# A change to a kernel

A Trainium2 kernel in raw Bass. Each change is traced through the code before it is run; then its result is given, and at the end why.

## The inputs

From the reference program:

~~~python
kernel_name = 'mk_macaron_d2_jaxref_r8_58c84e'
~~~

The reference program's inputs, by name, type and shape:

~~~text
L0_attn_x: float32 [32, 256, 128]
L0_attn_W_qkv: float32 [384, 128]
L0_attn_b_qkv: float32 [384]
L0_ffn_router_w: float32 [128, 8]
L0_ffn_w1: float32 [8, 128, 512]
L0_ffn_b1: float32 [8, 512]
L0_ffn_w2: float32 [8, 512, 128]
L0_ffn_b2: float32 [8, 128]
L0_ffn_gamma: float32 [8, 128]
L0_ffn_beta: float32 [8, 128]
L1_attn_w_q: float32 [128, 1024]
L1_attn_w_k: float32 [128, 1024]
L1_attn_w_v: float32 [128, 1024]
L1_attn_w_o: float32 [1024, 128]
L1_attn_rel_bias_table: float32 [32, 16]
L1_ffn_w_gate: float32 [352, 128]
L1_ffn_w_up: float32 [352, 128]
L1_ffn_w_down: float32 [128, 352]
~~~

## The kernel

This version passes the check below. Parts that the changes do not touch are left out, as marked.

~~~python
from contextlib import ExitStack
import numpy as np
import concourse.bass as bass
import concourse.mybir as mybir
F32 = mybir.dt.float32
F16 = mybir.dt.float16
I32 = mybir.dt.int32
U32 = mybir.dt.uint32
ALU = mybir.AluOpType
ACT = mybir.ActivationFunctionType
AX = mybir.AxisListType
P = 128
D = 128
SEQ = 256
# ... lines 15 to 19 left out
GN = GT * P
SEQ_TILES = SEQ // P
GROUP_SEQS = GN // SEQ
# ... lines 23 to 66 left out
class LayerNorm:
# ... lines 68 to 91 left out
    def raw(self, v, first, count, x_res):
        for r in range(count):
            t = bass.ds(first + r, 1)
# ... lines 95 to 99 left out
def loop_groups(eng, first, last, body):
    if last > first:
        with eng.Fori(first, last) as i:
# ... lines 103 to 105 left out
def loop_and_peel(eng, before, behind, body):
    for i in range(before):
        body(i)
    loop_groups(eng, before, GROUPS - behind, body)
    for i in range(GROUPS - behind, GROUPS):
        body(i)
def decay_attention(nc, name, x_res, ident, wqkv_dram, bqk_dram, bv_dram, decay_dram, combine):
    with ExitStack() as stack:
# ... lines 114 to 123 left out
        sT = m.sb("sT", [P, GROUP_SEQS, 3 * P])
# ... lines 125 to 132 left out
        s_ps = [m.ps(f"s_ps{b}", [P, 512]) for b in range(GROUP_SEQS)]
# ... lines 134 to 152 left out
        def _(v):
# ... lines 154 to 165 left out
            def body(i):
                chain.restart()
                for b in range(GROUP_SEQS):
                    v.wait_ge(s_done, i * GROUP_SEQS + (b + 1))
# ... lines 170 to 185 left out
        def _(act):
# ... lines 187 to 202 left out
            def body(i):
                if there(i, 1):
                    act.wait_ge(s_done, (i + 1) * GROUP_SEQS)
# ... lines 206 to 221 left out
        def _(pe):
# ... lines 223 to 238 left out
            def scores(i):
                pe.wait_ge(q_ready, i + 1)
                pe.wait_ge(k_ready, i + 1)
                for b in range(GROUP_SEQS):
# ... lines 243 to 246 left out
            def outputs(i):
                pe.wait_ge(v_ready, i + 1)
                pe.wait_ge(o_free, i + 1)
                for b in range(GROUP_SEQS):
                    pe.wait_ge(s_ready, i * GROUP_SEQS + (b + 1))
# ... lines 252 to 309 left out
def route_tokens(nc, name, x_res, ident, a, w, dram_rows, scattered):
    with ExitStack() as stack:
# ... lines 312 to 318 left out
        before = m.sb("before", [P, P], F16)
# ... lines 320 to 373 left out
        def _(sp):
# ... lines 375 to 377 left out
            sp.dma_start(before_f32[:], a["before"]).then_inc(loaded, 16)
# ... lines 379 to 392 left out
        def _(v):
            chain = Chain(v, link)
            def statistics(i, first):
                ln.statistics_part(v, chain, lambda r: x_res[:, i * STEP + r, :], 0)
                if not first:
# ... lines 398 to 470 left out
            v.tensor_copy(before[:], before_f32[:]).then_inc(before_ready, 1)
# ... lines 472 to 479 left out
        def _(act):
# ... lines 481 to 489 left out
            def turned(i):
                for half in range(2):
                    act.wait_ge(z_turned, i * 2 + (half + 1))
                    act.activation(zT[:, half * GN:(half + 1) * GN], t_ps[half][:], ACT.Copy).then_inc(zT_ready, 1)
# ... lines 494 to 508 left out
        def _(pe):
            def turn_and_route(j, s):
                i = j * 2 + s
                pe.wait_ge(z_ready, i + 1)
                for half in range(2):
                    for r in range(GT):
                        ins = pe.transpose(t_ps[half][:, r * P:(r + 1) * P], z[s][:, half * GT + r, :], ident[:])
                    ins.then_inc(z_turned, 1)
                for half in range(2):
                    pe.wait_ge(zT_ready, i * 2 + (half + 1))
                    for r in range(half * GT, (half + 1) * GT):
                        ins = pe.matmul(r_ps[:, r, :], zT[:, r * P:(r + 1) * P], router[:], start=True, stop=True)
                ins.then_inc(logits_done, 1)
            def count_before(i):
                pe.wait_ge(both_ready, i + 1)
                for r in range(STEP):
                    for q in range(r):
                        pe.matmul(f_ps[:, r, :], ones[:], both[:, q, :], start=(q == 0), stop=False)
                    pe.matmul(f_ps[:, r, :], before[:], both[:, r, :], start=(r == 0), stop=True)
# ... lines 528 to 550 left out
def run_experts(nc, name, ident, w, dram_rows, dram_results):
    with ExitStack() as stack:
# ... lines 553 to 576 left out
        def set_pairs(eng, pair, first=1):
            for j in range(first):
                pair(j)
            loop_groups(eng, first, SETS // 2 - 1, pair)
# ... lines 581 to 622 left out
        def _(pe):
# ... lines 624 to 630 left out
            def up(n, b):
                e = expert(pe, n, b)
                pe.wait_ge(low_ready, n * SET + (b + 1))
                for half in range(HALVES):
                    if not (first_set(n) and b == 0):
                        pe.wait_ge(h_ready, (n * SET + b) * HALVES + (half + 1 - HALVES))
                    for q in range(2):
                        c = half * 2 + q
                        high = w["w1_high"][:, bass.ds(e, 1), c, :].rearrange("p e f -> p (e f)")
                        low = w["w1_low"][:, bass.ds(e, 1), c, :].rearrange("p e f -> p (e f)")
                        pe.matmul(h_ps[half][:, q, :], high, zT_high[:, b, :], start=True, stop=False)
                        pe.matmul(h_ps[half][:, q, :], high, zT_low[:, b, :], start=False, stop=False)
                        ins = pe.matmul(h_ps[half][:, q, :], low, zT_high[:, b, :], start=False, stop=True)
# ... lines 644 to 672 left out
        def _(act):
# ... lines 674 to 678 left out
            def hidden(n, b):
                e = expert(act, n, b)
                for half in range(HALVES):
                    act.wait_ge(h_done, (n * SET + b) * HALVES + (half + 1))
                    for q in range(2):
                        c = half * 2 + q
                        ins = act.activation(hT[:, b, c, :], h_ps[half][:, q, :], ACT.Gelu, scale=1.0 / (EXPERT_Z_SCALE * W1_SCALE),
# ... lines 686 to 703 left out
        def _(v):
# ... lines 705 to 719 left out
            def statistics(first, last):
                for part in range(first, last):
# ... lines 722 to 909 left out
def fp4_ffn(nc, name, x_res, ident, w_up_gate, w_down, ln, raw_there, out_dram):
    with ExitStack() as stack:
# ... lines 912 to 947 left out
        def _(v):
# ... lines 949 to 966 left out
            def body(i):
                chain.restart()
                hidden(i, (0, 1))
                if there(i, -2):
                    add_output(i - 2)
# ... lines 972 to 984 left out
            def add_output(i):
                v.wait_ge(o_done, i + 1)
                xg = x_res[:, bass.ds(i * GT, GT), :]
                v.scalar_tensor_tensor(xg, o_ps[:], 0.5, xg, ALU.mult, ALU.add).then_inc(o_free, 1)
# ... lines 989 to 1000 left out
            add_output(GROUPS - 2)
            add_output(GROUPS - 1)
# ... lines 1003 to 1110 left out
HEADS = 16
D_HEAD = 64
BUCKETS = 32
MAX_DISTANCE = 128
HUGE = float(np.finfo(np.float32).max)
QUAD = 4
QUADS = HEADS // QUAD
# ... lines 1118 to 1127 left out
UNITS = GROUP_SEQS * QUAD
GROUP_UNITS = QUADS * UNITS
# ... lines 1130 to 1162 left out
def combine_and_prepare(nc, name, x_res, ident, bias, w_up_gate, w_down, norms, combine, a):
    with ExitStack() as stack:
        m = Memory(nc, stack, name)
        weights = Fp4Weights(m, w_up_gate, w_down, ident, a)
        position = PositionBias(nc, m, bias, a)
        link = m.sem("link")
        if combine:
            combine.allocate(m)
        block = stack.enter_context(nc.Block())
        @block.sync
        def _(sp):
            position.load(sp)
            weights.load(sp)
            position.skew(sp)
        @block.tensor
        def _(pe):
            position.pick(pe)
            weights.turn(pe)
        @block.scalar
        def _(act):
            position.keep(act)
            position.turn_round(act)
            weights.keep(act)
        @block.gpsimd
        def _(pool):
            if combine:
                combine.gather_all(pool)
        @block.vector
        def _(v):
            chain = Chain(v, link)
            def complete(i):
                combine.add(v, i)
                norms.raw(v, i * GT, GT, x_res)
            def complete_groups(first, last):
                loop_groups(v, first, last, complete)
            weights.zero(v)
            chain.restart()
            if combine:
                complete(0)
                complete_groups(1, GROUPS // 2)
            weights.quantise(v, chain)
            if combine:
                complete_groups(GROUPS // 2, GROUPS)
def bias_attention(nc, name, x_res, ident, bias, norms, a):
    with ExitStack() as stack:
        m = Memory(nc, stack, name)
        wqT = m.sb("wqT", [P, HEADS // 2, D])
        wkT = m.sb("wkT", [P, HEADS // 2, D])
        wv = m.sb("wv", [P, HEADS * D_HEAD])
        wo = m.sb("wo", [P, HEADS // 2, D])
        a_high = m.sb("a_high", [P, HEADS, D], F16)
        a_low = m.sb("a_low", [P, HEADS, D], F16)
        wv_high = m.sb("wv_high", [P, HEADS * D_HEAD], F16)
        wv_low = m.sb("wv_low", [P, HEADS * D_HEAD], F16)
        wo_high = m.sb("wo_high", [P, HEADS // 2, D], F16)
        wo_low = m.sb("wo_low", [P, HEADS // 2, D], F16)
        z = m.sb("z", [P, GT, D])
        zT = m.sb("zT", [P, 2, GN], F16)
        keyT = m.sb("keyT", [P, 2, GN], F16)
        gT = [m.sb(f"gT{b}", [P, 2, QUAD, GN], F16) for b in range(2)]
        val = [m.sb(f"val{b}", [P, GT, QUAD_W]) for b in range(2)]
        neg = [m.sb(f"neg{b}", [P, SEQ_TILES, SEQ]) for b in range(2)]
        neg_max = [m.sb(f"neg_max{b}", [P, SEQ_TILES]) for b in range(2)]
        prob = [m.sb(f"prob{b}", [P, SEQ_TILES, SEQ]) for b in range(PROBS)]
        total = [m.sb(f"total{b}", [P, SEQ_TILES]) for b in range(PROBS)]
        inverse = [m.sb(f"inverse{b}", [P, SEQ_TILES]) for b in range(PROBS)]
        probT = [m.sb(f"probT{b}", [P, SEQ_TILES, SEQ]) for b in range(2)]
        ctxT_high = m.sb("ctxT_high", [P, QUAD_CHUNKS, SEQ], F16)
        ctxT_low = m.sb("ctxT_low", [P, QUAD_CHUNKS, SEQ], F16)
        ln = LayerNorm(m, GT, 1e-5)
        s_ps = [m.ps(f"s_ps{b}", [P, SEQ_TILES, SEQ]) for b in range(2)]
        t_ps = [m.ps(f"t_ps{b}", [P, SEQ_TILES, SEQ]) for b in range(2)]
        c_ps = [m.ps(f"c_ps{b}", [P, QUAD_CHUNKS, SEQ]) for b in range(2)]
        act_ps = m.ps("act_ps", [P, 512])
        dve_ps = m.ps("dve_ps", [P, 512])
        loaded, link = m.sem("loaded"), m.sem("link")
        z_ready, act_done, act_taken = m.sem("z_ready"), m.sem("act_done"), m.sem("act_taken")
        dve_done, dve_taken = m.sem("dve_done"), m.sem("dve_taken")
        s_done, max_ready, prob_ready = m.sem("s_done"), m.sem("max_ready"), m.sem("prob_ready")
        turned, probT_ready_act, probT_ready_dve = m.sem("turned"), m.sem("probT_ready_act"), m.sem("probT_ready_dve")
        exp_ready, inverse_ready = m.sem("exp_ready"), m.sem("inverse_ready")
        c_done, ctx_high, ctx_ready = m.sem("c_done"), m.sem("ctx_high"), m.sem("ctx_ready")
        a_done, a_kept, wv_kept, wo_kept = m.sem("a_done"), m.sem("a_kept"), m.sem("wv_kept"), m.sem("wo_kept")
# ... lines 1246 to 1252 stand in the diff
            return i * ACT_USES + (ACT_LEAD + g * QUAD + n + (1 if g == QUADS - 1 else 0))
        def z_use(i):
            return i * ACT_USES + (ACT_LEAD + (QUADS - 1) * QUAD)
# ... lines 1256 to 1263 stand in the diff
            if g > 0:
                return g_use(i, g - 1, n) + 1
# ... lines 1266 to 1273 stand in the diff
            first = n // 2 * 2 * QUAD + n % 2
            return slice(first, n // 2 * 2 * QUAD + 2 * QUAD, 2)
        def a_bank(n):
            return (s_ps + t_ps)[n][:].rearrange("p t (h d) -> p (t h) d", d=D)
        def quad_of(k):
            return k // UNITS
        def unit_behind(i, k, n):
            return (i, k + n) if k + n < GROUP_UNITS else (i + 1, k + n - GROUP_UNITS)
        def unit_before(i, k, n):
            if k >= n:
                return (i, k - n)
            return None if first_group(i) else (i - 1, k - n + GROUP_UNITS)
        def follows(i, g):
            return (i, g + 1) if g + 1 < QUADS else (i + 1, 0)
        def early(i, k, n):
            return isinstance(i, int) and i * GROUP_UNITS + k < n
        @block.sync
        def _(sp):
            sp.dma_start(wqT[:], a["wqT"]).then_inc(loaded, 16)
            sp.dma_start(wkT[:], a["wkT"]).then_inc(loaded, 16)
            sp.dma_start(wv[:], a["wv"]).then_inc(loaded, 16)
            sp.dma_start(wo[:], a["wo"]).then_inc(loaded, 16)
        @block.vector
        def _(v):
            chain = Chain(v, link)
            def norm_statistics(i, part):
                ln.statistics_part(v, chain, lambda r: x_res[:, i * GT + r, :], part)
            def norm_apply(i):
                ln.normalise(v, lambda r: z[:, r, :], lambda r: x_res[:, i * GT + r, :]).then_inc(z_ready, 1)
            def statistics_behind(i, number):
                v.wait_ge(dve_taken, number + 1)
                v.sem_inc(max_begun, 1)
                norms.raw(v, i * GT, GT, x_res)
            def biased_max(i, k):
                h = quad_of(k) * QUAD + k % QUAD
                v.wait_ge(s_done, i * GROUP_UNITS + (k + 1))
                if not early(i, k, 2):
                    v.wait_ge(exp_ready, i * GROUP_UNITS + (k - 1))
                v.sem_inc(max_begun, 1)
                for t in range(SEQ_TILES):
                    ins = v.tensor_tensor_reduce(neg[k % 2][:, t, :], s_ps[k % 2][:, t, :], bias[:, t, h, :], -1.0 / SCORE_SCALE, HUGE,
                                                 ALU.add, ALU.min, neg_max[k % 2][:, t:t + 1])
                ins.then_inc(max_ready, 1)
            def invert(i, k):
                v.wait_ge(exp_ready, i * GROUP_UNITS + (k + 1))
                v.reciprocal(inverse[k % PROBS][:], total[k % PROBS][:]).then_inc(inverse_ready, 1)
            def keep_probT(i, k):
                v.wait_ge(turned, i * GROUP_UNITS + (k + 1))
                v.tensor_copy(probT[k % 2][:], t_ps[k % 2][:]).then_inc(probT_ready_dve, 1)
            def keep_v(i, g, half, number):
                v.wait_ge(dve_done, number + 1)
                v.tensor_scalar(val[g % 2][:, 2 * half:2 * half + 2, :], dve_ps[:].rearrange("p (t n) -> p t n", t=2),
                                1.0 / (Z_SCALE * V_SCALE), None, ALU.mult).then_inc(dve_taken, 1)
            def keep_low_z(i):
                v.wait_ge(high_ready, g_number(i, 0))
                v.scalar_tensor_tensor(zT[:, 1, :], act_ps[:], Z_SCALE, zT[:, 0, :], ALU.mult, ALU.subtract)\
                    .then_inc(act_taken, 1)
            def keep_low_g(i, g, n):
                v.wait_ge(high_ready, g_number(i, g * QUAD + n + 1))
                v.scalar_tensor_tensor(gT[g % 2][:, 1, n, :], act_ps[:], G_SCALE / (Z_SCALE * A_SCALE), gT[g % 2][:, 0, n, :],
                                       ALU.mult, ALU.subtract).then_inc(act_taken, 1)
            def keep_keys(i):
                v.wait_ge(s_done, i * GROUP_UNITS + 1)
                v.tensor_copy(keyT[:], zT[:]).then_inc(key_ready, 1)
            def add_output(i, b, number):
                v.wait_ge(dve_done, number + 1)
                xs = x_res[:, bass.ds(i * GT + b * SEQ_TILES, SEQ_TILES), :]
                v.scalar_tensor_tensor(xs, dve_ps[:, 0:SEQ_TILES * D].rearrange("p (t d) -> p t d", d=D),
                                       1.0 / (CTX_SCALE * O_SCALE), xs, ALU.mult, ALU.add).then_inc(dve_taken, 1)
            def keep_low_ctx(i, blk):
                v.wait_ge(ctx_high, i * (GROUP_UNITS // QUAD) + (blk + 1))
                v.scalar_tensor_tensor(ctxT_low[:], c_ps[blk % 2][:], CTX_SCALE, ctxT_high[:], ALU.mult, ALU.subtract)\
                    .then_inc(ctx_ready, 1)
            def body(i, first, ahead):
                chain.restart()
                for k in range(GROUP_UNITS):
                    g, j = quad_of(k), k % UNITS
                    has_next = g + 1 < QUADS or ahead
                    if k + 1 < GROUP_UNITS or ahead:
                        invert(*unit_behind(i, k, 1))
                    if g == QUADS - 1 and j == 0 and ahead:
                        keep_low_z(i + 1)
                    if j == 3 and not (first and g == 0):
                        keep_low_ctx(*((i, 2 * g - 1) if g > 0 else (i - 1, 2 * QUADS - 1)))
                    if j == 7:
                        keep_low_ctx(i, 2 * g)
                    if k + 3 < GROUP_UNITS or ahead:
                        biased_max(*unit_behind(i, k, 3))
                    if j - 1 in G_SLOTS and has_next:
                        keep_low_g(*follows(i, g), G_SLOTS.index(j - 1))
                    before = unit_before(i, k, 1)
                    if k % 2 == 0 and before:
# ... lines 1366 to 1380 stand in the diff
                        norm_apply(i + 1)
            chain.restart()
            for part in range(ln.PARTS):
                norm_statistics(0, part)
            norm_apply(0)
            v.wait_ge(loaded, 64)
            v.tensor_scalar(wv_high[:], wv[:], V_SCALE, None, ALU.mult).then_inc(wv_kept, 1)
            v.wait_ge(wv_kept, 1)
            v.scalar_tensor_tensor(wv_low[:], wv[:], V_SCALE, wv_high[:], ALU.mult, ALU.subtract).then_inc(wv_kept, 1)
            v.tensor_scalar(wo_high[:], wo[:], O_SCALE, None, ALU.mult).then_inc(wo_kept, 1)
            v.wait_ge(wo_kept, 1)
            v.scalar_tensor_tensor(wo_low[:], wo[:], O_SCALE, wo_high[:], ALU.mult, ALU.subtract).then_inc(wo_kept, 1)
            for n in range(QUADS):
                v.wait_ge(a_kept, 2 * n + 1)
                v.scalar_tensor_tensor(a_low[:, a_heads(n), :], a_bank(n), A_SCALE, a_high[:, a_heads(n), :], ALU.mult, ALU.subtract).then_inc(a_kept, 1)
            keep_low_z(0)
            for n in range(QUAD):
                keep_low_g(0, 0, n)
            for half in range(2):
                keep_v(0, 0, half, half)
            for k in range(3):
                biased_max(0, k)
            invert(0, 0)
            body(0, True, True)
            loop_groups(v, 1, GROUPS - 1, lambda i: body(i, False, True))
# ... lines 1406 to 1415 stand in the diff
                act.wait_ge(max_ready, i * GROUP_UNITS + (k + 1))
                if not early(i, k, PROBS):
                    act.wait_ge(turned, i * GROUP_UNITS + (k - PROBS + 1))
                for t in range(SEQ_TILES):
                    ins = act.activation(prob[k % PROBS][:, t, :], neg[k % 2][:, t, :], ACT.Exp, bias=neg_max[k % 2][:, t:t + 1],
                                         scale=-1.0, accum_out=total[k % PROBS][:, t:t + 1])
                ins.then_inc(exp_ready, 1)
            def keep_probT(i, k):
                act.wait_ge(turned, i * GROUP_UNITS + (k + 1))
                act.activation(probT[k % 2][:], t_ps[k % 2][:], ACT.Copy).then_inc(probT_ready_act, 1)
            def take_high_ctx(i, blk):
                act.wait_ge(c_done, i * (GROUP_UNITS // QUAD) + (blk + 1))
                act.activation(ctxT_high[:], c_ps[blk % 2][:], ACT.Copy, scale=CTX_SCALE).then_inc(ctx_high, 1)
            def take_high_z(number):
                act.wait_ge(act_done, number + 1)
                act.activation(zT[:, 0, :], act_ps[:], ACT.Copy, scale=Z_SCALE).then_inc(high_ready, 1)
            def take_high_g(g, n, number):
                act.wait_ge(act_done, number + 1)
                act.activation(gT[g % 2][:, 0, n, :], act_ps[:], ACT.Copy, scale=G_SCALE / (Z_SCALE * A_SCALE))\
                    .then_inc(high_ready, 1)
            def body(i, first, ahead):
                for k in range(GROUP_UNITS):
                    g, j = quad_of(k), k % UNITS
                    has_next = g + 1 < QUADS or ahead
                    if g == QUADS - 1 and j == 0 and ahead:
                        take_high_z(z_use(i))
                    if j - 1 in G_SLOTS and has_next:
                        n = G_SLOTS.index(j - 1)
                        take_high_g((g + 1) % QUADS, n, g_use(i, g, n))
                    before = unit_before(i, k, 1)
                    if k % 2 and before:
                        keep_probT(*before)
                    if j == 2 and not (first and g == 0):
                        take_high_ctx(*((i, 2 * g - 1) if g > 0 else (i - 1, 2 * QUADS - 1)))
                    if j == 6:
                        take_high_ctx(i, 2 * g)
                    if k + 2 < GROUP_UNITS or ahead:
                        exponent(*unit_behind(i, k, 2))
            act.preload_act_table_set("exp_and_others")
            act.wait_ge(loaded, 64)
            for n in range(QUADS):
                act.wait_ge(a_done, n + 1)
                if n > 0:
                    act.wait_ge(a_kept, 2 * n)
                act.activation(a_high[:, a_heads(n), :], a_bank(n), ACT.Copy, scale=A_SCALE).then_inc(a_kept, 1)
            take_high_z(0)
            for n in range(QUAD):
                take_high_g(0, n, 1 + n)
            exponent(0, 0)
            exponent(0, 1)
            body(0, True, True)
            loop_groups(act, 1, GROUPS - 1, lambda i: body(i, False, True))
            body(GROUPS - 1, False, False)
            take_high_ctx(GROUPS - 1, 2 * QUADS - 1)
        @block.gpsimd
        def _(pool):
            def normalise(i, k):
                pool.wait_ge(inverse_ready, i * GROUP_UNITS + (k + 1))
                pool.tensor_tensor(prob[k % PROBS][:], prob[k % PROBS][:],
                                   inverse[k % PROBS][:].unsqueeze(2).to_broadcast([P, SEQ_TILES, SEQ]), ALU.mult)\
                    .then_inc(prob_ready, 1)
            def body(i, ahead):
                for k in range(GROUP_UNITS):
                    if k + 1 < GROUP_UNITS or ahead:
                        normalise(*unit_behind(i, k, 1))
            normalise(0, 0)
            body(0, True)
            loop_groups(pool, 1, GROUPS - 1, lambda i: body(i, True))
            body(GROUPS - 1, False)
        @block.tensor
        def _(pe):
            def turn_z(i, number):
                pe.wait_ge(z_ready, i + 1)
                if not (isinstance(i, int) and i == 0):
                    pe.wait_ge(act_taken, number)
                for r in range(GT):
                    ins = pe.transpose(act_ps[:, r * P:(r + 1) * P], z[:, r, :], ident[:])
                ins.then_inc(act_done, 1)
            def three_passes(out, lhsT, rhs, first=True, last=True):
                pe.matmul(out, lhsT[0], rhs[0], start=first, stop=False)
                pe.matmul(out, lhsT[0], rhs[1], start=False, stop=False)
                return pe.matmul(out, lhsT[1], rhs[0], start=False, stop=last)
            def project_g(g, n, number):
                h = g * QUAD + n
                pe.wait_ge(act_taken, number)
                three_passes(act_ps[:], (a_high[:, h, :], a_low[:, h, :]), (zT[:, 0, :], zT[:, 1, :])).then_inc(act_done, 1)
            def project_v(g, half, number, first=False):
                if not first:
                    pe.wait_ge(dve_taken, number)
                cols = slice(g * QUAD_W, (g + 1) * QUAD_W)
                for r in range(2):
                    toks = slice((2 * half + r) * P, (2 * half + r + 1) * P)
                    ins = three_passes(dve_ps[:, r * QUAD_W:(r + 1) * QUAD_W], (zT[:, 0, toks], zT[:, 1, toks]),
                                       (wv_high[:, cols], wv_low[:, cols]))
                ins.then_inc(dve_done, 1)
            def scores(i, k):
                g, b, hd = quad_of(k), k % UNITS // QUAD, k % QUAD
                if b == 0:
                    pe.wait_ge(act_taken, g_ready(i, g, hd))
                if k == UNITS:
                    pe.wait_ge(key_ready, i + 1)
                if not early(i, k, 2):
                    pe.wait_ge(max_ready, i * GROUP_UNITS + (k - 1))
                keys = zT if g == 0 else keyT
                toks = slice(b * SEQ, (b + 1) * SEQ)
                for t in range(SEQ_TILES):
                    rows = slice(b * SEQ + t * P, b * SEQ + (t + 1) * P)
                    ins = three_passes(s_ps[k % 2][:, t, :], (gT[g % 2][:, 0, hd, rows], gT[g % 2][:, 1, hd, rows]),
                                       (keys[:, 0, toks], keys[:, 1, toks]))
                ins.then_inc(s_done, 1)
            def turn_prob(i, k):
                pe.wait_ge(prob_ready, i * GROUP_UNITS + (k + 1))
                if not early(i, k, 2):
                    pe.wait_ge(probT_ready_dve if k % 2 else probT_ready_act, i * (GROUP_UNITS // 2) + k // 2)
                for t in range(SEQ_TILES):
                    for c in range(SEQ_TILES):
                        ins = pe.transpose(t_ps[k % 2][:, c, t * P:(t + 1) * P], prob[k % PROBS][:, t, c * P:(c + 1) * P], ident[:])
                ins.then_inc(turned, 1)
            def context(i, k):
                g, b, hd, blk = quad_of(k), k % UNITS // QUAD, k % QUAD, k // QUAD
                if k % UNITS == 0:
                    pe.wait_ge(dve_taken, v_taken(i, g))
                if hd == 0 and not early(i, k, 2 * QUAD):
                    pe.wait_ge(ctx_ready, i * (GROUP_UNITS // QUAD) + (blk - 1))
                pe.wait_ge(probT_ready_dve if k % 2 else probT_ready_act, i * (GROUP_UNITS // 2) + (k // 2 + 1))
                rows = slice(hd % 2 * D_HEAD, hd % 2 * D_HEAD + D_HEAD)
                for c in range(SEQ_TILES):
                    ins = pe.matmul(c_ps[blk % 2][rows, hd // 2, :], val[g % 2][:, b * SEQ_TILES + c, hd * D_HEAD:(hd + 1) * D_HEAD],
                                    probT[k % 2][:, c, :], start=(c == 0), stop=(c == SEQ_TILES - 1))
                if hd == QUAD - 1:
                    ins.then_inc(c_done, 1)
            def project_out(i, blk, number):
                pe.wait_ge(ctx_ready, i * (GROUP_UNITS // QUAD) + (blk + 1))
                pe.wait_ge(dve_taken, number)
                for t in range(SEQ_TILES):
                    toks = slice(t * P, (t + 1) * P)
                    for c in range(QUAD_CHUNKS):
                        pair = blk // GROUP_SEQS * QUAD_CHUNKS + c
                        ins = three_passes(dve_ps[:, t * D:(t + 1) * D], (ctxT_high[:, c, toks], ctxT_low[:, c, toks]),
                                           (wo_high[:, pair, :], wo_low[:, pair, :]), first=(c == 0), last=(c == QUAD_CHUNKS - 1))
                ins.then_inc(dve_done, 1)
            def body(i, first, ahead):
                for k in range(GROUP_UNITS):
                    g, j = quad_of(k), k % UNITS
                    has_next = g + 1 < QUADS or ahead
                    if k + 3 < GROUP_UNITS or ahead:
                        scores(*unit_behind(i, k, 3))
                    before = unit_before(i, k, 2)
                    if before:
                        context(*before)
                    turn_prob(i, k)
# ... lines 1567 to 1581 stand in the diff
                    rows = slice(h % 2 * D_HEAD, h % 2 * D_HEAD + D_HEAD)
                    ins = pe.matmul(a_bank(n)[:, j, :], wqT[rows, h // 2, :], wkT[rows, h // 2, :], start=True, stop=True)
                ins.then_inc(a_done, 1)
            turn_z(0, 0)
            pe.wait_ge(a_kept, 2 * QUADS)
            pe.wait_ge(wv_kept, 2)
            pe.wait_ge(wo_kept, 2)
            for n in range(QUAD):
                project_g(0, n, 1 + n)
            for half in range(2):
                project_v(0, half, half, first=(half == 0))
            for k in range(3):
                scores(0, k)
            body(0, True, True)
            loop_groups(pe, 1, GROUPS - 1, lambda i: body(i, False, True))
            body(GROUPS - 1, False, False)
# ... lines 1598 to 1604 stand in the diff
    x_dram = a["x"].rearrange("(t p) d -> p t d", p=P)
    out_dram = out.rearrange("(t p) d -> p t d", p=P)
    per = TILES // STREAM_PARTS
    with ExitStack() as stack:
        m = Memory(nc, stack, "top_", clears=False)
        x_res = m.sb("x_res", [P, TILES, D])
        ident = m.sb("ident", [P, P])
        stream_in = m.sem("stream_in")
        with nc.Block() as block:
            @block.sync
            def _(sp):
                for n in range(STREAM_PARTS):
                    sp.dma_start(x_res[:, n * per:(n + 1) * per, :], x_dram[:, n * per:(n + 1) * per, :]).then_inc(stream_in, 16)
                sp.dma_start(ident[:], a["ident"]).then_inc(stream_in, 16)
                sp.wait_ge(stream_in, 16 * (STREAM_PARTS + 1))
        w_up_gate = m.sb("w_up_gate", [P, 2 * INNER])
        w_down = m.sb("w_down", [P, CHUNK_COUNT, P])
        bias = m.sb("bias", [P, SEQ_TILES, HEADS, SEQ])
        norms = LayerNorm(m, TILES, 1e-5)
        dram_rows, dram_results = sparse_buffers(nc)
        routes = {"gate": m.sb("gate", [P, TOP_K, TILES]),
                  "result_of": m.sb("result_of", [P, TILES, TOP_K], U32)}
        combine, raw_there = None, False
        for n, phase in enumerate(PHASES):
            if phase[0] == "A" and phase[1] == "0":
                decay_attention(nc, f"p{n}_", x_res, ident, a["wqkv"], a["bqk"], a["bv"], a["decay"], combine)
            if phase[0] == "M":
                left = moe(nc, f"p{n}_", x_res, ident, a, dram_rows, dram_results, routes, m)
            if phase[0] == "C":
                combine_and_prepare(nc, f"p{n}_", x_res, ident, bias, w_up_gate, w_down, norms, combine, a)
                raw_there = combine is not None
            if phase[0] == "F":
                fp4_ffn(nc, f"p{n}_", x_res, ident, w_up_gate, w_down, norms, raw_there, out_dram if n == len(PHASES) - 1 else None)
                raw_there = False
            if phase == "A1":
                bias_attention(nc, f"p{n}_", x_res, ident, bias, norms, a)
                raw_there = True
            combine = left if phase[0] == "M" else None
def shape_constants():
    k = np.arange(P)[:, None]
    q = np.arange(SEQ)[None, :]
    def decayed(dist):
        return np.where(dist >= 0, ALPHA ** np.maximum(dist, 0), 0.0) / np.sqrt(D)
    decay = np.concatenate([decayed(q - k), decayed(q[:, 0:P] - k)], axis=1)
    distance = (SEQ - 1) - np.arange(DISTANCES)
    half, exact = BUCKETS // 2, BUCKETS // 4
    far = np.maximum(np.abs(distance), 1).astype(np.float32) / np.float32(exact)
    by_log = exact + (np.log(far) / np.float32(np.log(MAX_DISTANCE / exact)) * np.float32(half - exact)).astype(np.int32)
    bucket = np.where(np.abs(distance) < exact, np.abs(distance), np.minimum(by_log, half - 1)) + half * (distance > 0)
    bucket_of = (np.arange(BUCKETS)[:, None] == bucket[None, :]).astype(np.float32)
    return {"bucket_of": bucket_of, "ident": np.eye(P, dtype=np.float32), "decay": decay.astype(np.float32),
            "expert_ids": np.arange(EXPERTS, dtype=np.float32),
            "region_start": np.arange(EXPERTS, dtype=np.float32) * REGION,
            "block_ids": np.arange(BLOCKS, dtype=np.float32)[None, :],
            "before": np.triu(np.ones((P, P), np.float32), 1)}
def layouts(w):
    def c(a):
        return np.ascontiguousarray(a)
    return {
        "x": c(w["L0_attn_x"].reshape(TOKENS, D)),
        "wqkv": c(w["L0_attn_W_qkv"].T),
        "bqk": c(w["L0_attn_b_qkv"].reshape(3, D)[0:2].T),
        "router": c(w["L0_ffn_router_w"]),
        "w1": c(w["L0_ffn_w1"].reshape(EXPERTS, D, CHUNKS, P).transpose(1, 0, 2, 3)),
        "b1": c(w["L0_ffn_b1"].reshape(EXPERTS, CHUNKS, P).transpose(2, 0, 1)),
        "w2": c(w["L0_ffn_w2"].reshape(EXPERTS, CHUNKS, P, D).transpose(2, 0, 1, 3)),
        "b2": c(w["L0_ffn_b2"]),
        "gamma": c(w["L0_ffn_gamma"]),
        "beta": c(w["L0_ffn_beta"]),
        "w_gate": c(w["L1_ffn_w_gate"]),
        "w_up": c(w["L1_ffn_w_up"]),
        "w_down": c(w["L1_ffn_w_down"]),
        "bias_table": c(w["L1_attn_rel_bias_table"]),
        "wqT": c(w["L1_attn_w_q"].T.reshape(HEADS // 2, P, D).transpose(1, 0, 2)),
        "wkT": c(w["L1_attn_w_k"].T.reshape(HEADS // 2, P, D).transpose(1, 0, 2)),
        "wv": c(w["L1_attn_w_v"]),
        "wo": c(w["L1_attn_w_o"].reshape(HEADS // 2, P, D).transpose(1, 0, 2)),
        "bv": c(w["L0_attn_b_qkv"].reshape(3, D)[2]),
    }
def kernel(**inputs):
# ... lines 1685 to 1695 left out
~~~

## The check

Each version is built for the chip and then run in the instruction-level simulator with its race detector on. The run must end, and the outputs must be finite and agree with the reference within bounds. A version can fail by a data race, a semaphore race, a deadlock, NaN or inf, wrong values, a read of memory that it has not written, or a refusal by the build. The simulator fills memory that was never written with NaN and refuses most reads of bytes that still belong to an earlier tile. The race detector takes semaphore waits and drains, with what follows from them, as order. Queue order serves between TensorE's matmuls and transposes, except in the row-tile case below; on another engine it does not order a compute instruction's write after an earlier compute instruction's read, whatever the distance. It also counts as data races, when nothing orders them, two engines on one PSUM bank and 32-partition quadrant, reads included; two matmuls from different row tiles of one tiling mode into one bank and quadrant; and two Pool instructions in which different Q7 cores both read or both write the same 16 partitions, the cores being counted from each operand's start partition. A wait on an engine's compute instruction covers its earlier compute instructions. Most reads of SBUF or PSUM bytes last written under another tensor's name are refused, padding included.

## Change 1, to the kernel above

~~~diff
--- before.py
+++ after.py
@@ -1246,7 +1246,7 @@
         high_ready, key_ready = m.sem("high_ready"), m.sem("key_ready")
         max_begun = m.sem("max_begun")
         block = stack.enter_context(nc.Block())
-        G_SLOTS, V_SLOTS = (0, 2, 4, 6), (1, 5)
+        G_SLOTS, V_SLOTS = (0, 2, 4, 6), (2, 6)
         ACT_LEAD, ACT_USES = 1 + QUAD, HEADS + 1
         DVE_LEAD, DVE_USES = 2, 4 * QUADS
         def g_use(i, g, n):
@@ -1256,8 +1256,8 @@
         def dve_use(i, g, n):
             first_quad = isinstance(i, int) and i == 0 and g == 0
             last_quad = isinstance(i, int) and i == GROUPS - 1 and g == QUADS - 1
-            lacking = (n + 1) // 2 if last_quad else 0
-            return i * DVE_USES + (DVE_LEAD - 1 + g * 4 + n - lacking + (1 if first_quad and n == 0 else 0))
+            lacking = (2 if n >= 4 else n // 2) if last_quad else 0
+            return i * DVE_USES + (DVE_LEAD - 2 + g * 4 + n - lacking + (1 if first_quad and n == 1 else 0))
         def first_group(i):
             return isinstance(i, int) and i == 0
         def g_ready(i, g, n):
@@ -1266,8 +1266,8 @@
             return ACT_LEAD if first_group(i) else g_use(i - 1, QUADS - 1, n) + 1
         def v_taken(i, g):
             if g > 0:
-                return dve_use(i, g - 1, 2) + 1
-            return DVE_LEAD if first_group(i) else dve_use(i - 1, QUADS - 1, 2) + 1
+                return dve_use(i, g - 1, 3) + 1
+            return DVE_LEAD if first_group(i) else dve_use(i - 1, QUADS - 1, 3) + 1
         def g_number(i, n):
             return i * (1 + HEADS) + (n + 1)
         def a_heads(n):
@@ -1366,15 +1366,13 @@
                         keep_probT(*before)
                     if j == 2 and g == 0:
                         keep_keys(i)
-                    if j == 4 and not (first and g == 0):
-                        add_output(i if g > 0 else i - 1, 1, dve_use(i, g, 1))
-                    if j == 5 and g == 0 and not first:
-                        statistics_behind(i - 1, dve_use(i, g, 1))
+                    if j in (1, 5) and not (first and g == 0):
+                        add_output(i if g > 0 else i - 1, j // 4, dve_use(i, g, j // 4 * 2))
+                    if j == 6 and g == 0 and not first:
+                        statistics_behind(i - 1, dve_use(i, g, 2))
                     if j - 1 in V_SLOTS and has_next:
                         half = V_SLOTS.index(j - 1)
-                        keep_v(*follows(i, g), half, dve_use(i, g, 2 * half))
-                    if j == 0 and before:
-                        add_output(before[0], 0, dve_use(before[0], quad_of(before[1]), 3))
+                        keep_v(*follows(i, g), half, dve_use(i, g, 2 * half + 1))
                     if g == 1 and j >= UNITS - ln.PARTS and ahead:
                         norm_statistics(i + 1, j - (UNITS - ln.PARTS))
                     if g == QUADS - 2 and j == 2 and ahead:
@@ -1406,10 +1404,10 @@
             body(GROUPS - 1, False, False)
             last = GROUPS - 1
             keep_probT(last, GROUP_UNITS - 1)
-            add_output(last, 0, dve_use(last, QUADS - 1, 3))
+            add_output(last, 0, dve_use(last, QUADS - 1, 4))
             keep_low_ctx(last, 2 * QUADS - 1)
-            add_output(last, 1, dve_use(last, QUADS - 1, 3) + 1)
-            statistics_behind(last, dve_use(last, QUADS - 1, 3) + 1)
+            add_output(last, 1, dve_use(last, QUADS - 1, 5))
+            statistics_behind(last, dve_use(last, QUADS - 1, 5))
         @block.scalar
         def _(act):
             def exponent(i, k):
@@ -1567,15 +1565,14 @@
                     if j in G_SLOTS and has_next:
                         n = G_SLOTS.index(j)
                         project_g((g + 1) % QUADS, n, g_use(i, g, n))
-                    if j == 3 and not (first and g == 0):
-                        project_out(*((i, 2 * g - 1) if g > 0 else (i - 1, 2 * QUADS - 1)), dve_use(i, g, 1))
+                    if j in (0, 4) and not (first and g == 0):
+                        quad_before = (i, 2 * g - 2) if g > 0 else (i - 1, 2 * QUADS - 2)
+                        project_out(quad_before[0], quad_before[1] + j // 4, dve_use(i, g, j // 2))
                     if j in V_SLOTS and has_next:
                         half = V_SLOTS.index(j)
-                        project_v((g + 1) % QUADS, half, dve_use(i, g, 2 * half))
+                        project_v((g + 1) % QUADS, half, dve_use(i, g, 2 * half + 1))
                     if g == QUADS - 2 and j == 7 and ahead:
                         turn_z(i + 1, z_use(i))
-                    if j == 7:
-                        project_out(i, 2 * g, dve_use(i, g, 3))
             pe.wait_ge(loaded, 64)
             for n in range(QUADS):
                 for j, h in enumerate(range(HEADS)[a_heads(n)]):
@@ -1598,7 +1595,8 @@
             last = GROUPS - 1
             context(last, GROUP_UNITS - 2)
             context(last, GROUP_UNITS - 1)
-            project_out(last, 2 * QUADS - 1, dve_use(last, QUADS - 1, 3) + 1)
+            for b in range(GROUP_SEQS):
+                project_out(last, 2 * QUADS - 2 + b, dve_use(last, QUADS - 1, 4 + b))
 PHASES = ("M0", "A0", "M1", "C1", "F0", "A1", "F1")
 STREAM_PARTS = 4
 def build(nc, a, out):
~~~

### Trace

1. Hunks in order.
   - V_SLOTS goes from (1, 5) to (2, 6): PE `project_v` at j=2, 6, DVE `keep_v` at j=3, 7; buffers dve_ps, val.
   - `dve_use`: new numbering of the uses of dve_ps; semaphores dve_done and dve_taken.
   - `v_taken`: half 1 is now use 3 of the quad.
   - DVE body: `add_output` at j=1 and 5, `statistics_behind` at g=0, j=6, `keep_v` with odd use numbers; x_res, dve_ps.
   - DVE tail: use numbers 4 and 5.
   - PE body: `project_out` at j=0 and 4 for the blocks of the previous quad; ctxT_high, ctxT_low, dve_ps.
   - PE tail: both blocks of the last quad are projected after the last two `context` calls.

2. Constants. GN=512 (act_ps is 512 wide and takes GT transposes of P), so GT=4 and GROUP_SEQS=2. QUAD=4 and QUADS=4 give UNITS=8, GROUP_UNITS=32, blocks 0..7 per group, DVE_USES=16, DVE_LEAD=2.

3. Does the use numbering match the actual order on dve_ps? The lead takes uses 0 and 1 (`keep_v(0, 0, half, half)`). Group 0, g=0 has only the two projections: `dve_use(0,0,1)` = 0+1+1 = 2 and `dve_use(0,0,3)` = 3. At g=1, n=0..3 gives 4..7; g=3 gives 12..15; group 1 starts at 16. In the last quad `project_out` at j=0 has n=0, giving 12 past the base, and at j=4 n=2 less 1, giving 13; the tail has n=4 less 2, giving 14, and n=5, giving 15. PE uses `j // 2` (0, 2) and DVE `j // 4 * 2` (0, 2). Both engines take out, v, out, v in the same order, so the numbers agree.

4. Does dve_ps have one owner at a time? Each PE use but the first waits `dve_taken` at its number, which means that all earlier uses were taken; each DVE use waits `dve_done` at number+1. The bank alternates cleanly, matmul groups included.

5. val. `context` of quad g waits `v_taken` = `dve_use(i, g-1, 3) + 1`; for i=0, g=1 that is 4, after half 1 (use 3). For WAR, val[(g+1)%2] was last read by `context` of unit 8(g-1)+7, on PE at j=1 of quad g. `keep_v` half 0 waits on a `project_v` issued at j=2, and matmuls complete in program order per the Trainium skill's TensorE page. Closed.

6. zT. In quad 3 `project_v(0, 0)` at j=2 reads the next group's zT; `project_g` at j=0 of that quad waits `act_taken` past the z use (`g_use` adds 1 there), so `keep_low_z` is done. Its overwriting by `take_high_z` waits on `turn_z` at g=2, j=7, after the last old reader, `project_v` at j=6. Closed.

7. x_res. `add_output` at use N waits on a `project_out` that itself waited `dve_taken` N, so the earlier `add_output` on the same rows is complete. The earlier reads by `norm_apply` come before z_ready, which PE waited for. `statistics_behind(i - 1, dve_use(i, g, 2))` waits for the `add_output` of block b=1, and the b=0 one is earlier on the same engine. Closed.

8. Deadlock in the body? PE j=0 needs `keep_low_ctx(i, 2g)` and `keep_v` half 1, both in DVE's j=7 of the previous quad; those need scores up to unit 8g+10, which PE issues at that j=7, and a projection from j=6. PE j=2 needs DVE j=1, which needs scores 8g+4 from PE j=1. PE j=4 needs DVE j=3 (`keep_low_ctx` and `keep_v`), which needs scores 8g+6 from PE j=3 and c_done from PE j=1. PE j=6 needs DVE j=5, which needs scores from PE j=5. Every edge points back; no cycle.

9. ctxT_high and ctxT_low are single buffers, while `project_out` has moved later. Does the next block's write still follow the read? ACT runs `take_high_ctx(i, 2g+1)` at j=2 of quad g+1, with only `act.wait_ge(c_done, i * (GROUP_UNITS // QUAD) + (blk + 1))`. That increment sits on `context` of unit 8g+7, PE j=1 of quad g+1. `project_out` of block 2g is at j=0 of quad g+1, in front of it. So in the body c_done covers the read. For block 2g+1, `project_out` is at j=4 of quad g+1; the next write, block 2g+2, waits on `context` of unit 8(g+1)+3 at j=5. Also covered. DVE's ctxT_low write waits `ctx_high`, behind the same c_done. A group boundary is the same: j=0 runs `context` of unit 30 and then block 6, and j=1 runs unit 31.

10. The same question in the tail, with i = GROUPS-1. The last quad's block 6 is no longer projected inside the body: the block `if j == 7: project_out(i, 2 * g, ...)` is removed, and no quad 4 exists to reach its j=0. PE then issues:
   - `context(last, GROUP_UNITS - 2)`, unit 30;
   - `context(last, GROUP_UNITS - 1)`, unit 31, with hd=3, which increments c_done to base+8;
   - `project_out(last, 6, ...)`, reading ctxT_high and ctxT_low of block 6;
   - `project_out(last, 7, ...)`.

   ACT ends with `take_high_ctx(GROUPS - 1, 2 * QUADS - 1)`: it waits c_done ≥ base+8 and then writes all of ctxT_high from c_ps[1].

   The increment now comes from an instruction in front of the read of block 6, so it says nothing about that read. Does anything else hold ACT? Its last earlier calls in the body are `exponent`, up to unit 31, `take_high_ctx` of block 6 and `keep_probT` of unit 30; they wait on max_ready, c_done, `turned` and the like, all for work before unit 31's context. `project_out(last, 6)` waits ctx_ready for base+7 and dve_taken 14 past the base; neither holds back ACT. No line makes ACT wait on `dve_done` or `dve_taken`.

11. Does DVE's part of the tail hide it? DVE runs `add_output(last, 0, ...)`, which waits dve_done of block 6, before `keep_low_ctx(last, 2 * QUADS - 1)`. So ctxT_low is written after its read. ctxT_high is not: DVE's wait gives ACT nothing. In the earlier order block 6 was projected at j=7, in front of both tail contexts, so c_done base+8 covered it; that cover is what the move removes.

12. Could the tail deadlock first? `context` of unit 31 waits `probT_ready_dve`, from DVE's tail `keep_probT`, issued before `add_output`. Block 6 needs `keep_low_ctx(6)` from DVE's body j=7. Block 7 needs `keep_low_ctx(7)`, after `add_output` of block 6. It all ends.

13. Weighing. Numbering, dve_ps, val, zT, x_res and the body's ctxT traffic close. One fault stays: in the last group, ACT's write of ctxT_high for block 7 and PE's reads of ctxT_high for block 6 both start from unit 31's context, with nothing ordering them. The missing edge exists on every schedule, so the race detector should report a data race in SBUF; wrong values would be only its consequence. No build refusal is visible, as all operands keep their shapes. The forecast is a data race.

Verdict before the run: it fails with a data race (chance of passing: 4 in 100).

### Result

The version failed with a data race.

~~~text
RaceCondition: Single-core race (core 0)
WRITE(p5_ctxT_high) without proper synchronization with prior op READ(p5_ctxT_high) which is PE instruction #14308, but this WRITE is only synchronized with PE instructions through #14306.
Prior Instruction I-17701 :  PE Matmult out=[dt.float32@p5_dve_ps_set:[[512, 128], [1, 128]]] in=[dt.float16@p5_wo_low_set+768:[[1024, 128], [1, 128]], dt.float16@p5_ctxT_high_set:[[512, 128], [1, 128]]] start_tensor_calc=False stop_tensor_calc=False tile_size=(128, 128) tile_position=(0, 0) 
Current Instruction I-14920 : ACT Activation wait:S[p5_c_done]>=128 out=[dt.float16@p5_ctxT_high_set:[[512, 128], [1, 512]]] in=[dt.float32@p5_c_ps1_set:[[512, 128], [1, 512]], 0, 64, 0] func=ActivationFunctionType.Copy  update:S[p5_ctx_high]++1
~~~

## Trying a fix

Step 10 found this: `S[p5_c_done]>=128` covers PE through #14306, while #14308 is block 6's `ctxT_high` times `wo_low` pass. A repair must put block 6's `project_out` before unit 31's `context`, as the body does; that needs no new semaphore.

~~~diff
--- before.py
+++ after.py
@@ -1594,7 +1594,6 @@
             body(GROUPS - 1, False, False)
             last = GROUPS - 1
-            context(last, GROUP_UNITS - 2)
-            context(last, GROUP_UNITS - 1)
             for b in range(GROUP_SEQS):
+                context(last, GROUP_UNITS - 2 + b)
                 project_out(last, 2 * QUADS - 2 + b, dve_use(last, QUADS - 1, 4 + b))
 PHASES = ("M0", "A0", "M1", "C1", "F0", "A1", "F1")
~~~

The count of 128 on `c_done` now comes after every read of block 6, so ACT's write is ordered. Block 6 needs `keep_low_ctx` from DVE's j=7 and use 13 taken at j=5; neither needs unit 31's `context`, so no cycle appears. Uses 14 and 15 keep their order and all counts stay. A fault hidden behind this late one is possible but unlikely, since the body already ran under the detector. Chance of passing: 93 in 100.

The patched version passed the check.

The run confirms that block 6's reads now stand in front of the `context` that carries the awaited `c_done`; the patched version was not run on a chip. The patch cures the fault and keeps the change's new slots. It gives up issuing unit 31's `context` ahead of block 6's projection. A wait by ACT on `dve_done` for block 6, before its last `take_high_ctx`, would be another place to mend, so the sentence "A repair must put block 6's `project_out` before unit 31's `context`" was too strong.

## Why change 1 failed

The deciding rule is the check's: a wait on an engine's compute instruction covers that instruction and its earlier compute instructions, not later ones. The Trainium skill's TensorE page supports it with matmuls completing in program order. Before the change, block 6's `project_out` at j=7 stood in front of unit 31's `context`, which protected `ctxT_high`. On a chip (not run) engines synchronise only through semaphores, by the Trainium skill's architecture page, so ACT may overwrite operands still being read: harm is possible.

The trace in hindsight. Step 10 decided it, and the patched version bears it out: moving only block 6's reads in front of the last `context` was enough to pass. Step 9 had rightly cleared the body, where each `project_out` stands in front of the context that lets the next write start. Step 11 correctly spared `ctxT_low`.

One claim switches its index. Step 8: "PE j=0 needs `keep_low_ctx(i, 2g)` and `keep_v` half 1, both in DVE's j=7 of the previous quad". The j=0 projection takes block 2g-2 by the current quad's g; 2g, like the 8g+10 beside it, fits only if g names the previous quad, while the same step uses the current quad's g elsewhere. The no-cycle finding stands.

The steps that decide the tail race, 9 to 11, rest on printed lines.

To carry over. When a reader of a single-buffered tile is moved behind the instruction whose semaphore releases that tile's next writer, check the peeled tail separately from the loop, since the loop's interleaving may keep the order that the tail loses.
